# A change to a kernel

A Trainium2 kernel in raw Bass for eight cores. Each change is traced through the code before it is run; then its result is given, and at the end why.

## The inputs

From the reference program:

~~~python
kernel_name = 'mk_sandwich_d1_jaxref_1024_6b115f'
def setup_inputs(seed: int = 0):
    np.random.seed(seed)
    _w = jnp.asarray
    def _L0_attn_setup():
        import jax, jax.numpy as jnp
        import numpy as np
        N_HEADS = 16
        key = jax.random.key(seed)
        k_x, k_q, k_k, k_v, k_o = jax.random.split(key, 5)
        N, S, D = (8, 4096, 1024)
        scale = 0.02
        return {'x': jax.random.normal(k_x, (N, S, D), dtype=jnp.float32), 'Wq': jax.random.normal(k_q, (D, D), dtype=jnp.float32) * scale, 'Wk': jax.random.normal(k_k, (D, D), dtype=jnp.float32) * scale, 'Wv': jax.random.normal(k_v, (D, D), dtype=jnp.float32) * scale, 'Wo': jax.random.normal(k_o, (D, D), dtype=jnp.float32) * scale, 'bo': jnp.zeros((D,), dtype=jnp.float32)}
    _L0_attn_in = _L0_attn_setup()
    def _L0_ffn_setup():
        import jax, jax.numpy as jnp
        import numpy as np
        from jax import lax
        T, B, I, M, O = (256, 64, 1024, 1024, 1024)
        def _xavier(key, shape):
            fan_out, fan_in = shape
            limit = float(np.sqrt(6.0 / (fan_in + fan_out)))
            return jax.random.uniform(key, shape, jnp.float32, -limit, limit)
        key = jax.random.key(seed)
        ks = jax.random.split(key, 9)
        x = jax.random.normal(ks[0], (T, B, I), jnp.float32)
        return {'x': x, 'wf': _xavier(ks[1], (M, I)), 'uf': _xavier(ks[2], (M, M)), 'bf': jnp.zeros((M,), jnp.float32), 'wi': _xavier(ks[3], (M, I)), 'ui': _xavier(ks[4], (M, M)), 'bi': jnp.zeros((M,), jnp.float32), 'wc': _xavier(ks[5], (M, I)), 'uc': _xavier(ks[6], (M, M)), 'bc': jnp.zeros((M,), jnp.float32), 'wo': _xavier(ks[7], (O, I)), 'uo': _xavier(ks[8], (O, M)), 'bo': jnp.zeros((O,), jnp.float32), 'in_c': jnp.zeros((M,), jnp.float32)}
    _L0_ffn_in = _L0_ffn_setup()
    _d = {
        "L0_attn_x": _L0_attn_in["x"],
        "L0_attn_Wq": _L0_attn_in["Wq"],
        "L0_attn_Wk": _L0_attn_in["Wk"],
        "L0_attn_Wv": _L0_attn_in["Wv"],
        "L0_attn_Wo": _L0_attn_in["Wo"],
        "L0_attn_bo": _L0_attn_in["bo"],
        "L0_ffn_wf": _L0_ffn_in["wf"],
        "L0_ffn_uf": _L0_ffn_in["uf"],
        "L0_ffn_bf": _L0_ffn_in["bf"],
        "L0_ffn_wi": _L0_ffn_in["wi"],
        "L0_ffn_ui": _L0_ffn_in["ui"],
        "L0_ffn_bi": _L0_ffn_in["bi"],
        "L0_ffn_wc": _L0_ffn_in["wc"],
        "L0_ffn_uc": _L0_ffn_in["uc"],
        "L0_ffn_bc": _L0_ffn_in["bc"],
        "L0_ffn_wo": _L0_ffn_in["wo"],
        "L0_ffn_uo": _L0_ffn_in["uo"],
        "L0_ffn_bo": _L0_ffn_in["bo"],
        "L0_ffn_in_c": _L0_ffn_in["in_c"],
    }
    _x0 = _d["L0_attn_x"]
    _d["L0_attn_x"] = jax.random.normal(jax.random.fold_in(jax.random.key(seed), 1), (8, 4096, 1024), dtype=_x0.dtype)
    del _x0
    return _d
~~~

## The kernel

This version passes the check below. Parts that the changes do not touch are left out, as marked.

~~~python
import numpy as np
import ml_dtypes
import concourse.bass as bass
import concourse.mybir as mybir
from concourse.bass_utils import run_bass_kernel_spmd
F32 = mybir.dt.float32
BF16 = mybir.dt.bfloat16
AF = mybir.ActivationFunctionType
AL = mybir.AluOpType
AX = mybir.AxisListType.X
D = 1024
NB = 8
NT = 4
NCORES = 8
EPS = 1e-5
NG = 128
FW = ("wf", "uf", "wi", "ui", "wc", "uc", "wo2", "uo2")
def head_groups():
    return ([("V", 0, i // 2, i % 2) for i in range(8)]
            + [("K", 0, i // 2, i % 2) for i in range(8)]
            + [("Q", 0, i // 2, i % 2) for i in range(8)])
def slot_groups(G):
    if G >= NG:
        return {128: [("Z", 7, 2, 0), ("Z", 7, 2, 1)],
                130: [("Z", 7, 3, 0), ("Z", 7, 3, 1)]}.get(G, [])
    n, s = G // 16, G % 16
    out = []
    zt, zh = s // 4, s % 4
    if zh < 2:
        if zt < 2:
            if n > 0:
                out.append(("Z", n - 1, 2 + zt, zh))
        else:
            out.append(("Z", n, zt - 2, zh))
    if n < NB - 1:
        first = (s // 4) * 6 + (0, 1, 2, 4)[zh]
        for i in range(first, first + (1 if zh < 2 else 2)):
            if i < 8:
                out.append(("V", n + 1, i // 2, i % 2))
            elif i < 16:
                out.append(("K", n + 1, (i - 8) // 2, i % 2))
            else:
                out.append(("Q", n + 1, (i - 16) // 2, i % 2))
    return out
BIG = head_groups() + [k for G in range(NG + 3) for k in slot_groups(G)]
BN = {k: b for b, k in enumerate(BIG)}
ACT_CNT = []
DVE_CNT = []
# ... lines 49 to 51 left out
def hpos(hq):
    if hq < 16:
        return (hq // 4) * 4 + (hq + 2) % 4
    return hq
def hq_xw(v, half):
    return 4 * v + half if v < 4 else 16 + 2 * (v - 4) + half
def hq_cu(tt, half):
    return 4 * tt + 2 + half
def build():
    nc = bass.Bass("TRN2", target_bir_lowering=False)
    def din(name, shape, dt=F32):
        return nc.dram_tensor(name, shape, dt, kind="ExternalInput").ap()
    def dscr(name, shape, dt):
        return nc.dram_tensor(name, shape, dt, kind="Internal").ap()
    x_d = din("x", [32, 128, D])
    xr_d = din("xr", [32, 128, D])
    wq_d, wk_d, wv_d, wo_d = (din(n, [D, D]) for n in ("wqT", "wkT", "wvT", "woT"))
    bo_d = din("bo", [1, D])
    fw_d = [din(n + "T", [D, D]) for n in FW]
    bias_d = [din(n, [128, 8]) for n in ("bfv", "biv", "bcv", "incv")]
# ... lines 72 to 74 left out
    id_d = din("ident", [128, 128], BF16)
    out_d = nc.dram_tensor("out", [32, 128, D], F32, kind="ExternalOutput").ap()
    v_scr = dscr("v_scr", [32, 128, D], BF16)
# ... lines 78 to 81 left out
    BASE = 16512
    pos = [BASE]
    def region(size):
        o = pos[0]
        pos[0] += size
        assert pos[0] <= 229368
        return o
    def at(name, shape, dt, off):
        return nc.alloc_sbuf_tensor_at(name, shape, dt, offset=off)
    oWQ, oWK, oWV, oWO = (region(16384) for _ in range(4))
# ... lines 92 to 95 left out
    oVT = region(16384)
    oP = region(12288)
    oBO = region(4096)
    oXR = region(8192)
    oM = region(2048)
    wq, wk, wv, wo = (at(n, [128, 8192], BF16, o) for n, o in
                      (("wq", oWQ), ("wk", oWK), ("wv", oWV), ("wo", oWO)))
    qst = [at(f"qst{i}", [128, 8192], BF16, o) for i, o in enumerate((oQ0, oQ1))]
    kst = [at(f"kst{i}", [128, 8192], BF16, o) for i, o in enumerate((oK0, oK1))]
    xin = [at(f"xin{i}", [128, D], F32, oXZ + 4096 * i) for i in range(2)]
    zb = [at(f"zb{i}", [128, D], F32, oXZ + 8192 + 4096 * i) for i in range(2)]
    xln = [at(f"xln{i}", [128, D], BF16, oXLN + 2048 * i) for i in range(2)]
    xT = [at(f"xT{i}", [128, 4096], BF16, oXT + 8192 * i) for i in range(2)]
    vtok = [at(f"vtok{i}", [128, D], BF16, oVT + 2048 * i) for i in range(2)]
    vst = [at(f"vst{i}", [128, 16, 128], BF16, oVT + 4096 + 4096 * i) for i in range(3)]
    p32 = [at(f"p32_{i}", [128, 512], F32, oP + 2048 * i) for i in range(2)]
    pn = [at(f"pn{i}", [128, 512], BF16, oP + 4096 + 1024 * i) for i in range(2)]
    pt = [at(f"pt{i}", [128, 512], BF16, oP + 6144 + 1024 * i) for i in range(2)]
    zT = [at(f"zT{i}", [128, D], BF16, oP + 8192 + 2048 * i) for i in range(2)]
    bo_bc = at("bo_bc", [128, D], F32, oBO)
    xrb = [at(f"xrb{i}", [128, D], F32, oXR + 4096 * i) for i in range(2)]
    mo = [oM]
    def misc(name, shape, dt):
        n = shape[1] * (4 if dt is F32 else 2)
        o = mo[0]
        mo[0] += (n + 31) // 32 * 32
        assert mo[0] <= oM + 2048
        return at(name, shape, dt, o)
    ident = misc("ident_sb", [128, 128], BF16)
    bvec = [misc(f"bvec{i}", [128, 8], F32) for i in range(4)]
    hb = [misc(f"hb{i}", [128, 8], F32) for i in range(2)]
    c02 = misc("c02", [128, 8], F32)
    mhalf = misc("mhalf", [128, 1], F32)
    nm = [misc(f"nm{i}", [128, 4], F32) for i in range(2)]
    ls = [misc(f"ls{i}", [128, 4], F32) for i in range(2)]
    rl = [misc(f"rl{i}", [128, 4], F32) for i in range(2)]
    bst = [misc(f"bst{i}", [128, 12], F32) for i in range(2)]
    mv = [misc(f"mv{i}", [128, 2], F32) for i in range(2)]
    rs_ = [misc(f"rstd{i}", [128, 1], F32) for i in range(2)]
    bst1 = [misc(f"bst1_{i}", [128, 12], F32) for i in range(2)]
    mv1 = [misc(f"mv1_{i}", [128, 2], F32) for i in range(2)]
    rs1 = [misc(f"rstd1_{i}", [128, 1], F32) for i in range(2)]
    nmr1 = [misc(f"nmr1_{i}", [128, 1], F32) for i in range(2)]
    bst2 = [misc(f"bst2_{i}", [128, 12], F32) for i in range(2)]
    mv2 = [misc(f"mv2_{i}", [128, 2], F32) for i in range(2)]
    rs2 = [misc(f"rstd2_{i}", [128, 1], F32) for i in range(2)]
    fwt = [at(n, [128, 8192], BF16, o) for n, o in
           zip(FW, (oWV, oWK, oWQ, oQ0, oK0, oQ1, oK1, oXZ))]
    gat = [[at(f"{n}{i}", [128, 512], F32, oP + 6144 * i + 2048 * j)
            for j, n in enumerate(("tf", "ti", "tg"))] for i in range(2)]
    cst = at("cst", [128, 4096], F32, oWO)
    cbf = [at(f"cbf{i}", [128, 4096], BF16, oVT + 8192 * i) for i in range(2)]
    cu = [at(f"cu{i}", [128, D], F32, oWO + 4096 * i) for i in range(4)]
    hbuf = [at(f"hbuf{i}", [128, D], F32, oP + 4096 * i) for i in range(3)]
    h1 = [at(f"h1_{i}", [128, D], F32, (oQ0, oQ1, oK0)[i // 4] + 4096 * (i % 4))
          for i in range(12)]
    hx = {5: at("hx5", [128, 4096], BF16, oWV), 4: at("hx4", [128, 4096], BF16, oWV + 8192),
          3: at("hx3", [128, 4096], BF16, oWK), 2: at("hx2", [128, 4096], BF16, oWK + 8192),
          1: at("hx1", [128, 4096], BF16, oWQ), 0: at("hx0", [128, 4096], BF16, oWQ + 8192),
          7: xT[1], 6: xT[0]}
    def ps(name):
        return nc.alloc_psum_tensor(name, [128, 512], F32)
    big = [ps(f"ps_big{i}") for i in range(3)]
    psS = [ps(f"ps_s{i}") for i in range(2)]
    psO = [ps(f"ps_o{i}") for i in range(2)]
    psT = nc.alloc_psum_tensor("ps_t", [128, 1024], BF16)
    fbank = [big[0], big[1], big[2], psS[0]]
    hbank = [big[0], big[1], big[2], psS[0], psS[1], psO[0]]
    def sem(name):
        return nc.alloc_semaphore(name)
    d_x = [sem(f"d_x{i}") for i in range(2)]
    d_c = sem("d_c")
    d_w = {k: sem(f"d_w{k}") for k in "VKQZ"}
    d_vs = [sem(f"d_vs{i}") for i in range(2)]
    d_vl = [sem(f"d_vl{i}") for i in range(3)]
    d_zs = [sem(f"d_zs{i}") for i in range(2)]
    d_pre = [sem(f"d_pre{i}") for i in range(8)]
    d_fw = [sem(f"d_fw{i}") for i in range(8)]
    d_lz = [sem(f"d_lz{i}") for i in range(2)]
    d_x1 = [sem(f"d_x1_{i}") for i in range(2)]
    d_xs = [sem(f"d_xs{i}") for i in range(2)]
    d_b2 = sem("d_b2")
# ... lines 178 to 180 left out
    s_ms, s_cst = sem("s_ms"), sem("s_cst")
    s_bs, s_bn, s_rs, s_ap = sem("s_bs"), sem("s_bn"), sem("s_rs"), sem("s_ap")
    s_t1, s_t1e = sem("s_t1"), sem("s_t1e")
    s_big, e_act, e_dve = sem("s_big"), sem("e_act"), sem("e_dve")
    s_s, s_rm, s_exp, s_rc, s_nrm = (sem(n) for n in ("s_s", "s_rm", "s_exp", "s_rc", "s_nrm"))
    s_tr, s_pv, s_oe = sem("s_tr"), sem("s_pv"), sem("s_oe")
# ... lines 187 to 190 left out
    s_ve, p_ve1, p_ve2, h_ve = (sem(n) for n in ("s_ve", "p_ve1", "p_ve2", "h_ve"))
    s_mh = sem("s_mh")
    s_f, g_ev, s_A, s_B, s_S, s_cb = (sem(n) for n in ("s_f", "g_ev", "s_A", "s_B", "s_S", "s_cb"))
    s_h, h_ev, h_th, h_bs, h_bn = (sem(n) for n in ("s_h", "h_ev", "h_th", "h_bs", "h_bn"))
    h_r, h_m, h_ap, h_po = (sem(n) for n in ("h_r", "h_m", "h_ap", "h_po"))
    ZLAST = {u: BN[("Z", u // 4, u % 4, 1)] for u in range(32)}
    def tensor(t):
        def group(key):
            kind, n, i, half = key
            b = BN[key]
            bank = big[b % 3]
            if b >= 3:
                if BIG[b - 3][0] != "Z":
                    t.wait_ge(e_act, ACT_CNT[b - 3])
                if BIG[b - 3][0] != "V":
                    t.wait_ge(e_dve, DVE_CNT[b - 3])
            if kind == "V":
                if half == 0:
                    t.wait_ge(s_t1e, n * 4 + i + 1)
                    if n == 0 and i == 0:
                        t.wait_ge(d_w["V"], 16)
                for ft in range(8):
                    mm = t.matmul(bank[:], xT[n % 2][:, ft * 512 + i * 128:ft * 512 + (i + 1) * 128],
                                  wv[:, ft * D + half * 512:ft * D + half * 512 + 512],
                                  start=ft == 0, stop=ft == 7)
            elif kind in "KQ":
                w = wk if kind == "K" else wq
                if i == 0:
                    t.wait_ge(s_t1e, n * 4 + 2 * half + 2)
                    if n == 0 and half == 0:
                        t.wait_ge(d_w[kind], 16)
                for e in range(2):
                    c = 2 * i + e
                    for ft in range(8):
                        mm = t.matmul(bank[:, e * 256:(e + 1) * 256],
                                      w[:, ft * D + c * 128:ft * D + (c + 1) * 128],
                                      xT[n % 2][:, ft * 512 + half * 256:ft * 512 + half * 256 + 256],
                                      start=ft == 0, stop=ft == 7)
            else:
                u = n * 4 + i
                if half == 0:
                    t.wait_ge(s_oe, 2 * u + 2)
                    if u == 0:
                        t.wait_ge(d_w["Z"], 16)
                for ft in range(8):
                    mm = t.matmul(bank[:], zT[u % 2][:, ft * 128:(ft + 1) * 128],
                                  wo[:, ft * D + half * 512:ft * D + half * 512 + 512],
                                  start=ft == 0, stop=ft == 7)
            mm.then_inc(s_big, 1)
        def scores(G):
            n = G // 16
            if G % 16 == 0:
                t.wait_ge(e_act, ACT_CNT[BN[("Q", n, 3, 1)]])
                t.wait_ge(e_dve, DVE_CNT[BN[("Q", n, 3, 1)]])
            if G == 0:
                t.wait_ge(d_c, 16 * 10)
            if G >= 2:
                t.wait_ge(s_exp, G - 1)
            tt, uu = (G % 16) // 4, G % 4
            for par in range(2):
                for e in range(2):
                    pk = par * 2 + e
                    base = (tt * 128 + par * 64 + (2 * uu + e) * 8) * 16
                    mm = t.matmul(psS[G % 2][:, pk * 128:(pk + 1) * 128],
                                  qst[n % 2][0:72, base:base + 128],
# ... lines 256 to 258 left out
        def values(G):
# ... lines 260 to 262 left out
            if uu == 0:
                t.wait_ge(d_vl[u % 3], 32 * (u // 3 + 1))
            if G % 2 == 0 and k >= 2:
                t.wait_ge(s_oe, k - 1)
            for e in range(2):
# ... lines 268 to 270 left out
                                  vst[u % 3][:, par * 8 + a, :],
                                  pt[G % 2][:, (par * 2 + e) * 128:(par * 2 + e + 1) * 128],
                                  start=par == 0, stop=par == 1)
            mm.then_inc(s_pv, 1)
        def flip1(u):
            t.wait_ge(s_ap, u + 1)
            if u >= 1:
                t.wait_ge(s_t1e, u)
            if u == 0:
                t.wait_ge(d_c, 16 * 10)
            for ft in range(8):
                mm = t.transpose(psT[:, ft * 128:(ft + 1) * 128],
                                 xln[u % 2][:, ft * 128:(ft + 1) * 128], ident[:])
            mm.then_inc(s_t1, 1)
        def flip2(u):
            t.wait_ge(p_ap, u + 1)
            if u >= 1:
                t.wait_ge(p_t2e, u)
            else:
                t.wait_ge(s_t1e, 32)
            for ft in range(8):
                mm = t.transpose(psT[:, ft * 128:(ft + 1) * 128],
                                 xln[u % 2][:, ft * 128:(ft + 1) * 128], ident[:])
            mm.then_inc(p_t2, 1)
        for u in range(4):
            flip1(u)
        for i, key in enumerate(head_groups()):
            group(key)
            if i in (1, 3, 5, 7):
                flip1(4 + i // 2)
        for G in range(NG + 3):
            n, s = G // 16, G % 16
            gs = slot_groups(G)
            if len(gs) > 0:
                group(gs[0])
            if G < NG:
                scores(G)
            if len(gs) > 1:
                group(gs[1])
            if 2 <= G < NG + 2:
                values(G - 2)
            if G < NG and s % 4 == 3:
                if n < 6:
                    flip1((n + 2) * 4 + s // 4)
                elif n == 6:
                    flip2(s // 4)
# ... lines 317 to 356 left out
        def h_free(hq):
            if hq < 4:
                t.wait_ge(g_ev, 189 + hq)
            elif hq >= 6:
                t.wait_ge(h_ev, hpos(hq - 6) + 1)
# ... lines 362 to 387 left out
                                  start=m2 == 0, stop=m2 == 7)
                mm.then_inc(s_h, 1)
        for v in range(32):
            xw(v)
            if v < 4:
                cuo(v)
    def vector(v):
        def stats1(u):
            r = u % 2
            v.wait_ge(d_x[r], 16 * (u // 2 + 1))
            v.bn_stats(bst[r][:, 0:6], xin[r][:, 0:512])
            v.bn_stats(bst[r][:, 6:12], xin[r][:, 512:1024]).then_inc(s_bs, 1)
            v.wait_ge(s_bs, u + 1)
            v.bn_aggr(mv[r][:], bst[r][:]).then_inc(s_bn, 1)
        def apply1(u):
            r = u % 2
            v.wait_ge(s_rs, u + 1)
            if u >= 2:
                v.wait_ge(s_t1, u - 1)
            v.tensor_scalar(xln[r][:], xin[r][:], mv[r][:, 0:1], rs_[r][:],
                            AL.subtract, AL.mult).then_inc(s_ap, 1)
        def flip1_out(u):
            n, tt = u // 4, u % 4
            v.wait_ge(s_t1, u + 1)
            dst = xT[n % 2][:].rearrange("p (f t) -> p f t", f=8)[:, :, tt * 128:(tt + 1) * 128]
            v.tensor_copy(dst, psT[:].rearrange("p (f t) -> p f t", f=8)).then_inc(s_t1e, 1)
        def evict(key):
            kind, n, i, half = key
            b = BN[key]
            bank = big[b % 3]
            if kind == "V":
                return
            v.wait_ge(s_big, b + 1)
            if kind == "Z":
                u = n * 4 + i
                if half == 0 and u >= 2:
                    v.wait_ge(d_zs[u % 2], 16 * (u // 2))
                if u == 0:
                    v.wait_ge(d_c, 16 * 10)
                c = slice(half * 512, half * 512 + 512)
                v.tensor_tensor(zb[u % 2][:, c], bank[:], bo_bc[:, c],
                                AL.add).then_inc(e_dve, 1)
            else:
                st = kst if kind == "K" else qst
                dst = st[n % 2][0:64, :].rearrange("p (t h) -> p t h", h=16)[
                    :, half * 256:(half + 1) * 256, 8 + 2 * i:10 + 2 * i]
                src = bank[64:128, :].rearrange("p (c t) -> p t c", c=2)
                if kind == "K":
                    v.tensor_copy(dst, src).then_inc(e_dve, 1)
                else:
                    v.tensor_scalar(dst, src, 0.125, None, AL.mult).then_inc(e_dve, 1)
        def recip(G):
            v.wait_ge(s_exp, G + 1)
            v.reciprocal(rl[G % 2][:], ls[G % 2][:]).then_inc(s_rc, 1)
        def rowmax(G):
            v.wait_ge(s_s, G + 1)
            v.reduce_max(nm[G % 2][:], psS[G % 2][:].rearrange("p (k c) -> p k c", k=4),
                         axis=AX, negate=True).then_inc(s_rm, 1)
        def ptrans(G):
            v.wait_ge(s_nrm, G + 1)
            if G >= 2:
                v.wait_ge(s_pv, G - 1)
            v.transpose(pt[G % 2][:], pn[G % 2][:]).then_inc(s_tr, 1)
        def post_stats(u):
            r = u % 2
            v.wait_ge(d_lz[r], 32 * (u // 2 + 1))
            v.bn_stats(bst1[r][:, 0:6], xin[r][:, 0:512])
            v.bn_stats(bst1[r][:, 6:12], xin[r][:, 512:1024]).then_inc(p_bs1, 1)
            v.wait_ge(p_bs1, u + 1)
            v.bn_aggr(mv1[r][:], bst1[r][:]).then_inc(p_bn1, 1)
        def post_x1(u):
            r = u % 2
            v.wait_ge(p_n1, u + 1)
            v.tensor_tensor(xrb[r][:], xrb[r][:], xin[r][:], AL.add).then_inc(p_x1, 1)
            v.wait_ge(p_x1, u + 1)
            v.bn_stats(bst2[r][:, 0:6], xrb[r][:, 0:512])
            v.bn_stats(bst2[r][:, 6:12], xrb[r][:, 512:1024]).then_inc(p_bs2, 1)
            v.wait_ge(p_bs2, u + 1)
            v.bn_aggr(mv2[r][:], bst2[r][:]).then_inc(p_bn2, 1)
        def post_apply(u):
            r = u % 2
            v.wait_ge(p_r2, u + 1)
            if u >= 2:
                v.wait_ge(p_t2, u - 1)
            else:
                v.wait_ge(s_t1, 31 + u)
            v.tensor_scalar(xln[r][:], xrb[r][:], mv2[r][:, 0:1], rs2[r][:],
                            AL.subtract, AL.mult).then_inc(p_ap, 1)
        def flip2_out(u):
            n, tt = u // 4, u % 4
            v.wait_ge(p_t2, u + 1)
            if tt == 0 and n >= 2:
                v.wait_ge(d_xs[n % 2], 16 * (n // 2))
            dst = xT[n % 2][:].rearrange("p (f t) -> p f t", f=8)[:, :, tt * 128:(tt + 1) * 128]
            v.tensor_copy(dst, psT[:].rearrange("p (f t) -> p f t", f=8)).then_inc(p_t2e, 1)
        stats1(0)
        for u in range(8):
            if u < 7:
                stats1(u + 1)
            apply1(u)
            if u >= 1:
                flip1_out(u - 1)
        flip1_out(7)
        v.wait_ge(d_c, 16 * 10)
        v.tensor_scalar(hb[0][:], bvec[0][:], 0.5, None, AL.mult)
        v.tensor_scalar(hb[1][:], bvec[1][:], 0.5, None, AL.mult)
        v.tensor_scalar(c02[:], bvec[3][:], 2.0, None, AL.mult).then_inc(s_cst, 1)
        for key in head_groups():
            evict(key)
        for G in range(NG + 3):
            n, s = G // 16, G % 16
            gs = slot_groups(G)
            if 1 <= G <= NG:
                recip(G - 1)
            if len(gs) > 0:
                evict(gs[0])
            if G < NG:
                rowmax(G)
            if 1 <= G <= NG:
                ptrans(G - 1)
            if len(gs) > 1:
                evict(gs[1])
            if G < NG:
                tt = s // 4
                if n < 6:
                    u = (n + 2) * 4 + tt
                    if s % 4 == 0:
                        if u > 8:
                            flip1_out(u - 1)
                        stats1(u)
                    elif s % 4 == 2:
# ... lines 519 to 534 left out
        v.tensor_copy(cbf[0][:].rearrange("p (m t) -> p m t", m=8),
                      bvec[3][:].unsqueeze(2).to_broadcast([128, 8, 512])).then_inc(s_c0, 1)
        for n in range(NB):
            for k in range(24):
                if k % 3 == 2:
# ... lines 540 to 542 left out
                    S_ = cst[:, mt * 512:(mt + 1) * 512]
# ... lines 544 to 571 left out
        def h_add(w):
            for half in range(2):
                hq = hq_xw(w, half)
                c = slice(half * 512, half * 512 + 512)
                v.wait_ge(s_h, hq + 1)
                if half == 0 and w >= 3:
                    v.wait_ge(h_po, w - 2)
                v.tensor_tensor(hbuf[w % 3][:, c], hbank[hq % 6][:], cu[w % 4][:, c],
                                AL.add).then_inc(h_ev, 1)
        def h_stats(w):
            r = w % 2
            v.wait_ge(h_th, w + 1)
            v.bn_stats(bst[r][:, 0:6], hbuf[w % 3][:, 0:512])
            v.bn_stats(bst[r][:, 6:12], hbuf[w % 3][:, 512:1024]).then_inc(h_bs, 1)
            v.wait_ge(h_bs, w + 1)
            v.bn_aggr(mv[r][:], bst[r][:]).then_inc(h_bn, 1)
        v.wait_ge(s_cb, 64)
        v.wait_ge(d_b2, 16)
        for w in range(32):
            if w < 4:
                for half in range(2):
                    hq = hq_cu(w, half)
                    c = slice(half * 512, half * 512 + 512)
                    v.wait_ge(s_h, hq + 1)
                    v.tensor_tensor(cu[w][:, c], hbank[hq % 6][:], bo_bc[:, c],
                                    AL.add).then_inc(h_ev, 1)
                v.wait_ge(h_ev, 4 * w + 2)
# ... lines 599 to 602 left out
    def scalar(a):
        def evict(key):
            kind, n, i, half = key
            b = BN[key]
            bank = big[b % 3]
            if kind == "Z":
                return
            a.wait_ge(s_big, b + 1)
            if kind == "V":
                u = n * 4 + i
                if half == 0 and u >= 2:
                    a.wait_ge(d_vs[u % 2], 16 * (u // 2))
                a.copy(vtok[u % 2][:, half * 512:half * 512 + 512], bank[:]).then_inc(e_act, 1)
            else:
                st = kst if kind == "K" else qst
                dst = st[n % 2][0:64, :].rearrange("p (t h) -> p t h", h=16)[
                    :, half * 256:(half + 1) * 256, 2 * i:2 * i + 2]
                a.activation(dst, bank[0:64, :].rearrange("p (c t) -> p t c", c=2), AF.Copy,
                             scale=1.0 if kind == "K" else 0.125).then_inc(e_act, 1)
        def exps(G):
            a.wait_ge(s_rm, G + 1)
            if G >= 2:
                a.wait_ge(s_nrm, G - 1)
            for pk in range(4):
                c = slice(pk * 128, (pk + 1) * 128)
                ex = a.activation(p32[G % 2][:, c], psS[G % 2][:, c], AF.Exp,
                                  bias=nm[G % 2][:, pk:pk + 1],
                                  accum_out=ls[G % 2][:, pk:pk + 1])
            ex.then_inc(s_exp, 1)
        def oevict(k):
            u, half = k // 2, k % 2
            a.wait_ge(s_pv, 2 * k + 2)
            if half == 0 and u >= 2:
                a.wait_ge(s_big, ZLAST[u - 2] + 1)
            dst = zT[u % 2][:].rearrange("p (t a q) -> p a t q", t=8, a=8)[:, half * 4:half * 4 + 4]
            a.copy(dst, psO[k % 2][:].rearrange("p (a t q) -> p a t q", a=4, t=8)).then_inc(s_oe, 1)
        def post_norm(u):
            r = u % 2
            a.wait_ge(p_m1, u + 1)
            a.activation(xin[r][:], xin[r][:], AF.Identity, bias=nmr1[r][:],
                         scale=rs1[r][:]).then_inc(p_n1, 1)
        for key in head_groups():
            evict(key)
        for G in range(NG + 3):
            n, s = G // 16, G % 16
            gs = slot_groups(G)
            if len(gs) > 0:
                evict(gs[0])
            if G < NG:
                exps(G)
            if len(gs) > 1:
                evict(gs[1])
            if n == 6 and G < NG and s % 4 == 0:
                post_norm(s // 4)
            if 2 <= G < NG + 2 and G % 2 == 1:
                oevict((G - 2) // 2)
        a.wait_ge(s_cst, 1)
        for n in range(NB):
            for k in range(24):
# ... lines 662 to 670 left out
                if gi < 2:
                    a.activation(gat[i % 2][gi][:], fbank[q % 4][:], AF.Tanh,
                                 bias=hb[gi][:, mt:mt + 1], scale=0.5).then_inc(g_ev, 1)
                else:
                    a.activation(gat[i % 2][2][:], fbank[q % 4][:], AF.Tanh,
                                 bias=bvec[2][:, mt:mt + 1]).then_inc(g_ev, 1)
                if n < NB - 1 and k % 5 == 1 and k < 20:
                    post_norm((n + 1) * 4 + k // 5)
        def h_apply(w):
            a.wait_ge(h_m, w + 1)
            a.activation(hbuf[w % 3][:], hbuf[w % 3][:], AF.Identity, bias=nmr1[w % 2][:],
                         scale=rs1[w % 2][:]).then_inc(h_ap, 1)
        for w in range(32):
            a.wait_ge(h_ev, hpos(hq_xw(w, 1)) + 1)
            a.activation(hbuf[w % 3][:], hbuf[w % 3][:], AF.Tanh).then_inc(h_th, 1)
            if w >= 1:
                h_apply(w - 1)
        h_apply(31)
    def gpsimd(g):
        for kind, dst, src in (("V", wv, wv_d), ("K", wk, wk_d), ("Q", wq, wq_d), ("Z", wo, wo_d)):
            g.dma_start(out=dst[:].rearrange("p (f m) -> p f m", f=8),
                        in_=src.rearrange("(f p) m -> p f m", p=128)).then_inc(d_w[kind], 16)
        g.memset(mhalf[:], -0.5).then_inc(s_mh, 1)
        g.wait_ge(s_mh, 1)
        for i in range(3):
            mem = g.memset(vst[i][:], 0.0)
        mem.then_inc(s_ms, 1)
        def rstd1(u):
            r = u % 2
            g.wait_ge(s_bn, u + 1)
            if u >= 2:
                g.wait_ge(s_ap, u - 1)
            g.tensor_scalar(rs_[r][:], mv[r][:, 1:2], EPS, None, AL.add).then_inc(s_ve, 1)
            g.wait_ge(s_ve, u + 1)
            g.tensor_tensor(rs_[r][:], rs_[r][:], mhalf[:], AL.pow).then_inc(s_rs, 1)
        def normp(G):
            g.wait_ge(s_rc, G + 1)
            if G >= 2:
                g.wait_ge(s_tr, G - 1)
            for pk in range(4):
                c = slice(pk * 128, (pk + 1) * 128)
                op = g.tensor_scalar(pn[G % 2][:, c], p32[G % 2][:, c], rl[G % 2][:, pk:pk + 1],
                                     1.0, AL.mult, AL.mult)
            op.then_inc(s_nrm, 1)
        def post_r1(u):
            r = u % 2
            g.wait_ge(p_bn1, u + 1)
            g.tensor_scalar(rs1[r][:], mv1[r][:, 1:2], EPS, None, AL.add).then_inc(p_ve1, 1)
            g.wait_ge(p_ve1, u + 1)
            g.tensor_tensor(rs1[r][:], rs1[r][:], mhalf[:], AL.pow).then_inc(p_r1, 1)
            g.wait_ge(p_r1, u + 1)
            g.tensor_scalar(nmr1[r][:], mv1[r][:, 0:1], rs1[r][:], -1.0,
                            AL.mult, AL.mult).then_inc(p_m1, 1)
        def post_r2(u):
            r = u % 2
            g.wait_ge(p_bn2, u + 1)
            g.tensor_scalar(rs2[r][:], mv2[r][:, 1:2], EPS, None, AL.add).then_inc(p_ve2, 1)
            g.wait_ge(p_ve2, u + 1)
            g.tensor_tensor(rs2[r][:], rs2[r][:], mhalf[:], AL.pow).then_inc(p_r2, 1)
        def precast(i):
            w, q = i // 4, i % 4
            g.dma_start(out=fw_scr[w].rearrange("p (f m) -> p f m", f=8)[:, 2 * q:2 * q + 2, :],
                        in_=fw_d[w].rearrange("(f p) m -> p f m", p=128)[:, 2 * q:2 * q + 2, :]
                        ).then_inc(d_pre[w], 16)
        for u in range(8):
            rstd1(u)
        for G in range(NG + 3):
# ... lines 738 to 754 left out
        def h_rstd(w):
            r = w % 2
            g.wait_ge(h_bn, w + 1)
            if w >= 2:
                g.wait_ge(h_ap, w - 1)
            g.tensor_scalar(rs1[r][:], mv[r][:, 1:2], EPS, None, AL.add).then_inc(h_ve, 1)
            g.wait_ge(h_ve, w + 1)
            g.tensor_tensor(rs1[r][:], rs1[r][:], mhalf[:], AL.pow).then_inc(h_r, 1)
            g.wait_ge(h_r, w + 1)
            g.tensor_scalar(nmr1[r][:], mv[r][:, 0:1], rs1[r][:], -1.0,
                            AL.mult, AL.mult).then_inc(h_m, 1)
        def h_out(w):
            g.wait_ge(h_ap, w + 1)
            g.wait_ge(d_h1[w % 12], 16 * (w // 12 + 1))
            g.tensor_tensor(h1[w % 12][:], h1[w % 12][:], hbuf[w % 3][:], AL.add).then_inc(h_po, 1)
        for w in range(32):
            h_rstd(w)
            if w >= 1:
                h_out(w - 1)
        h_out(31)
    def sync(s):
        def xload(u):
            if u >= 2:
                s.wait_ge(s_ap, u - 1)
            s.dma_start(out=xin[u % 2][:], in_=x_d[u]).then_inc(d_x[u % 2], 16)
        def vstore(u):
            s.wait_ge(e_act, ACT_CNT[BN[("V", u // 4, u % 4, 1)]])
            s.dma_start(out=v_scr[u], in_=vtok[u % 2][:]).then_inc(d_vs[u % 2], 16)
        def vload(u):
            s.wait_ge(d_vs[u % 2], 16 * (u // 2 + 1))
            if u < 3:
                s.wait_ge(s_ms, 1)
            else:
                s.wait_ge(s_pv, 4 * (u - 3) + 4)
            for par in range(2):
                src = bass.AP(tensor=v_scr.tensor, offset=u * 131072 + par * 65536,
                              ap=[[64, 128], [8192, 8], [1, 64]])
                s.dma_start(out=vst[u % 3][:, par * 8:par * 8 + 8, par * 64:par * 64 + 64],
                            in_=src).then_inc(d_vl[u % 3], 16)
        def zstore(u):
            s.wait_ge(e_dve, DVE_CNT[ZLAST[u]])
            s.dma_start(out=z_scr[u], in_=zb[u % 2][:]).then_inc(d_zs[u % 2], 16)
        def fload(w):
            s.wait_ge(d_pre[w], 64)
            s.dma_start(out=fwt[w][:], in_=fw_scr[w]).then_inc(d_fw[w], 16)
        def post_load(u):
            r = u % 2
            s.wait_ge(d_zs[r], 16 * (u // 2 + 1))
            if u < 2:
                s.wait_ge(s_ap, 32)
            else:
                s.wait_ge(p_x1, u - 1)
            s.dma_start(out=xin[r][:], in_=z_scr[u]).then_inc(d_lz[r], 16)
            if u >= 2:
                s.wait_ge(d_x1[r], 16 * (u // 2))
                s.wait_ge(p_ap, u - 1)
            s.dma_start(out=xrb[r][:], in_=xr_d[u]).then_inc(d_lz[r], 16)
        def post_store(u):
            s.wait_ge(p_x1, u + 1)
            s.dma_start(out=x1_scr[u], in_=xrb[u % 2][:]).then_inc(d_x1[u % 2], 16)
        def xs_store(n):
            s.wait_ge(p_t2e, 4 * n + 4)
            s.dma_start(out=xs_scr[n], in_=xT[n % 2][:]).then_inc(d_xs[n % 2], 16)
        xload(0)
        xload(1)
        s.dma_start(out=ident[:], in_=id_d).then_inc(d_c, 16)
        for i in range(2):
            s.dma_start(out=qst[i][64:72, :], in_=mq_d).then_inc(d_c, 16)
            s.dma_start(out=kst[i][64:72, :], in_=mk_d).then_inc(d_c, 16)
        for i in range(4):
            s.dma_start(out=bvec[i][:], in_=bias_d[i]).then_inc(d_c, 16)
        s.dma_start(out=bo_bc[:], in_=bass.AP(tensor=bo_d.tensor, offset=0,
                                              ap=[[0, 128], [1, D]])).then_inc(d_c, 16)
        for u in range(2, 10):
            xload(u)
        for u in range(4):
            vstore(u)
            if u < 3:
                vload(u)
        for G in range(NG + 3):
            n, sl = G // 16, G % 16
            if G < NG:
                if n < 6 and sl % 4 == 2 and (n + 2) * 4 + sl // 4 + 2 < 32:
                    xload((n + 2) * 4 + sl // 4 + 2)
                if n < 7 and sl in (1, 2, 3, 5):
                    vstore((n + 1) * 4 + (1, 2, 3, 5).index(sl))
                if (G + 6) % 4 == 0 and 3 <= (G + 6) // 4 < 32:
                    vload((G + 6) // 4)
            for key in slot_groups(G):
                if key[0] == "Z" and key[3] == 1:
                    zstore(key[1] * 4 + key[2])
            if n == 6:
                if sl == 0:
                    post_load(0)
                    post_load(1)
                elif sl % 4 == 1:
                    post_store(sl // 4)
                elif sl % 4 == 3 and sl // 4 < 2:
                    post_load(sl // 4 + 2)
                if sl == 6:
# ... lines 855 to 871 left out
        s.dma_start(out=bo_bc[:], in_=bass.AP(tensor=bo2_d.tensor, offset=0,
                                              ap=[[0, 128], [1, D]])).then_inc(d_b2, 16)
        for n in range(NB - 1):
            for tt in range(4):
# ... lines 876 to 888 left out
        def h1_load(w):
            n, tt = 7 - w // 4, w % 4
            if w >= 12:
                s.wait_ge(d_ho[w % 12], 16 * (w // 12))
            else:
                s.wait_ge(d_x1[(n * 4 + tt) % 2], 16 * 16)
            s.dma_start(out=h1[w % 12][:], in_=x1_scr[n * 4 + tt]).then_inc(d_h1[w % 12], 16)
        def hx_load(n):
            s.wait_ge(d_xs[n % 2], 16 * 3)
            s.dma_start(out=hx[n][:], in_=xs_scr[n]).then_inc(d_hx[n], 16)
# ... lines 899 to 926 left out
_CACHE = {}
HEADS = np.concatenate([np.arange(0, 16, 2), np.arange(1, 16, 2)])
def _rows_for_core(j):
    tt, a, q = np.meshgrid(np.arange(4), np.arange(8), HEADS, indexing="ij")
    return (256 * q + 32 * j + 8 * tt + a).reshape(-1)
def kernel(L0_attn_x, L0_attn_Wq, L0_attn_Wk, L0_attn_Wv, L0_attn_Wo,
# ... lines 933 to 937 left out
    TT = lambda a: np.ascontiguousarray(np.asarray(a, f32).T)
# ... lines 939 to 969 left out
~~~

## The check

Each version is built for the chip and then run in the instruction-level simulator with its race detector on. The run must end, and the outputs must be finite and agree with the reference within bounds. A version can fail by a data race, a semaphore race, a deadlock, NaN or inf, wrong values, a read of memory that it has not written, or a refusal by the build. The simulator fills memory that was never written with NaN and refuses most reads of bytes that still belong to an earlier tile.

## Change 1, to the kernel above

~~~diff
--- before.py
+++ after.py
@@ -16,7 +16,7 @@
 NG = 128
 FW = ("wf", "uf", "wi", "ui", "wc", "uc", "wo2", "uo2")
 def head_groups():
-    return ([("V", 0, i // 2, i % 2) for i in range(8)]
+    return ([("V", 0, i % 4, i // 4) for i in range(8)]
             + [("K", 0, i // 2, i % 2) for i in range(8)]
             + [("Q", 0, i // 2, i % 2) for i in range(8)])
 def slot_groups(G):
@@ -108,6 +108,8 @@
     xT = [at(f"xT{i}", [128, 4096], BF16, oXT + 8192 * i) for i in range(2)]
     vtok = [at(f"vtok{i}", [128, D], BF16, oVT + 2048 * i) for i in range(2)]
     vst = [at(f"vst{i}", [128, 16, 128], BF16, oVT + 4096 + 4096 * i) for i in range(3)]
+    vhead = [at(f"vhead{i}", [128, D], BF16, oP + 2048 * i) for i in range(4)]
+    xhead = [xin[0], xin[1], zb[0], zb[1]]
     p32 = [at(f"p32_{i}", [128, 512], F32, oP + 2048 * i) for i in range(2)]
     pn = [at(f"pn{i}", [128, 512], BF16, oP + 4096 + 1024 * i) for i in range(2)]
     pt = [at(f"pt{i}", [128, 512], BF16, oP + 6144 + 1024 * i) for i in range(2)]
@@ -165,7 +167,10 @@
         return nc.alloc_semaphore(name)
     d_x = [sem(f"d_x{i}") for i in range(2)]
     d_c = sem("d_c")
-    d_w = {k: sem(f"d_w{k}") for k in "VKQZ"}
+    d_xh = [sem(f"d_xh{i}") for i in range(4)]
+    d_vh = sem("d_vh")
+    d_id, d_b = sem("d_id"), sem("d_b")
+    d_w = {k: sem(f"d_w{k}") for k in ("V0", "V1", "K0", "K1", "Q0", "Q1", "Z")}
     d_vs = [sem(f"d_vs{i}") for i in range(2)]
     d_vl = [sem(f"d_vl{i}") for i in range(3)]
     d_zs = [sem(f"d_zs{i}") for i in range(2)]
@@ -207,8 +212,8 @@
             if kind == "V":
                 if half == 0:
                     t.wait_ge(s_t1e, n * 4 + i + 1)
-                    if n == 0 and i == 0:
-                        t.wait_ge(d_w["V"], 16)
+                if n == 0 and i == 0:
+                    t.wait_ge(d_w[f"V{half}"], 16)
                 for ft in range(8):
                     mm = t.matmul(bank[:], xT[n % 2][:, ft * 512 + i * 128:ft * 512 + (i + 1) * 128],
                                   wv[:, ft * D + half * 512:ft * D + half * 512 + 512],
@@ -217,8 +222,8 @@
                 w = wk if kind == "K" else wq
                 if i == 0:
                     t.wait_ge(s_t1e, n * 4 + 2 * half + 2)
-                    if n == 0 and half == 0:
-                        t.wait_ge(d_w[kind], 16)
+                if n == 0 and half == 0 and i % 2 == 0:
+                    t.wait_ge(d_w[f"{kind}{i // 2}"], 16)
                 for e in range(2):
                     c = 2 * i + e
                     for ft in range(8):
@@ -243,7 +248,7 @@
                 t.wait_ge(e_act, ACT_CNT[BN[("Q", n, 3, 1)]])
                 t.wait_ge(e_dve, DVE_CNT[BN[("Q", n, 3, 1)]])
             if G == 0:
-                t.wait_ge(d_c, 16 * 10)
+                t.wait_ge(d_c, 16 * 4)
             if G >= 2:
                 t.wait_ge(s_exp, G - 1)
             tt, uu = (G % 16) // 4, G % 4
@@ -277,7 +282,7 @@
             if u >= 1:
                 t.wait_ge(s_t1e, u)
             if u == 0:
-                t.wait_ge(d_c, 16 * 10)
+                t.wait_ge(d_id, 16)
             for ft in range(8):
                 mm = t.transpose(psT[:, ft * 128:(ft + 1) * 128],
                                  xln[u % 2][:, ft * 128:(ft + 1) * 128], ident[:])
@@ -296,8 +301,8 @@
             flip1(u)
         for i, key in enumerate(head_groups()):
             group(key)
-            if i in (1, 3, 5, 7):
-                flip1(4 + i // 2)
+            if key[0] == "Q" and i % 2 == 1:
+                flip1(4 + (i - 16) // 2)
         for G in range(NG + 3):
             n, s = G // 16, G % 16
             gs = slot_groups(G)
@@ -394,9 +399,13 @@
     def vector(v):
         def stats1(u):
             r = u % 2
-            v.wait_ge(d_x[r], 16 * (u // 2 + 1))
-            v.bn_stats(bst[r][:, 0:6], xin[r][:, 0:512])
-            v.bn_stats(bst[r][:, 6:12], xin[r][:, 512:1024]).then_inc(s_bs, 1)
+            xi = xhead[u % 4] if u < 8 else xin[r]
+            if u < 8:
+                v.wait_ge(d_xh[u % 4], 16 * (u // 4 + 1))
+            else:
+                v.wait_ge(d_x[r], 16 * (u // 2 - 3))
+            v.bn_stats(bst[r][:, 0:6], xi[:, 0:512])
+            v.bn_stats(bst[r][:, 6:12], xi[:, 512:1024]).then_inc(s_bs, 1)
             v.wait_ge(s_bs, u + 1)
             v.bn_aggr(mv[r][:], bst[r][:]).then_inc(s_bn, 1)
         def apply1(u):
@@ -404,7 +413,8 @@
             v.wait_ge(s_rs, u + 1)
             if u >= 2:
                 v.wait_ge(s_t1, u - 1)
-            v.tensor_scalar(xln[r][:], xin[r][:], mv[r][:, 0:1], rs_[r][:],
+            xi = xhead[u % 4] if u < 8 else xin[r]
+            v.tensor_scalar(xln[r][:], xi[:], mv[r][:, 0:1], rs_[r][:],
                             AL.subtract, AL.mult).then_inc(s_ap, 1)
         def flip1_out(u):
             n, tt = u // 4, u % 4
@@ -423,7 +433,7 @@
                 if half == 0 and u >= 2:
                     v.wait_ge(d_zs[u % 2], 16 * (u // 2))
                 if u == 0:
-                    v.wait_ge(d_c, 16 * 10)
+                    v.wait_ge(d_b, 16 * 5)
                 c = slice(half * 512, half * 512 + 512)
                 v.tensor_tensor(zb[u % 2][:, c], bank[:], bo_bc[:, c],
                                 AL.add).then_inc(e_dve, 1)
@@ -481,19 +491,25 @@
             dst = xT[n % 2][:].rearrange("p (f t) -> p f t", f=8)[:, :, tt * 128:(tt + 1) * 128]
             v.tensor_copy(dst, psT[:].rearrange("p (f t) -> p f t", f=8)).then_inc(p_t2e, 1)
         stats1(0)
-        for u in range(8):
-            if u < 7:
+        for u in range(4):
+            if u < 3:
                 stats1(u + 1)
             apply1(u)
             if u >= 1:
                 flip1_out(u - 1)
+        flip1_out(3)
+        for i, key in enumerate(head_groups()):
+            evict(key)
+            if key[0] == "K" and i % 2 == 1:
+                stats1(4 + (i - 8) // 2)
+                apply1(4 + (i - 8) // 2)
+            if key[0] == "Q" and i % 2 == 0 and i > 16:
+                flip1_out(3 + (i - 16) // 2)
         flip1_out(7)
-        v.wait_ge(d_c, 16 * 10)
+        v.wait_ge(d_b, 16 * 5)
         v.tensor_scalar(hb[0][:], bvec[0][:], 0.5, None, AL.mult)
         v.tensor_scalar(hb[1][:], bvec[1][:], 0.5, None, AL.mult)
         v.tensor_scalar(c02[:], bvec[3][:], 2.0, None, AL.mult).then_inc(s_cst, 1)
-        for key in head_groups():
-            evict(key)
         for G in range(NG + 3):
             n, s = G // 16, G % 16
             gs = slot_groups(G)
@@ -610,9 +626,10 @@
             a.wait_ge(s_big, b + 1)
             if kind == "V":
                 u = n * 4 + i
-                if half == 0 and u >= 2:
-                    a.wait_ge(d_vs[u % 2], 16 * (u // 2))
-                a.copy(vtok[u % 2][:, half * 512:half * 512 + 512], bank[:]).then_inc(e_act, 1)
+                if half == 0 and u >= 6:
+                    a.wait_ge(d_vs[u % 2], 16 * (u // 2 - 2))
+                vt = vhead[u] if u < 4 else vtok[u % 2]
+                a.copy(vt[:, half * 512:half * 512 + 512], bank[:]).then_inc(e_act, 1)
             else:
                 st = kst if kind == "K" else qst
                 dst = st[n % 2][0:64, :].rearrange("p (t h) -> p t h", h=16)[
@@ -621,6 +638,8 @@
                              scale=1.0 if kind == "K" else 0.125).then_inc(e_act, 1)
         def exps(G):
             a.wait_ge(s_rm, G + 1)
+            if G == 0:
+                a.wait_ge(d_vh, 16 * 4)
             if G >= 2:
                 a.wait_ge(s_nrm, G - 1)
             for pk in range(4):
@@ -641,6 +660,8 @@
             a.wait_ge(p_m1, u + 1)
             a.activation(xin[r][:], xin[r][:], AF.Identity, bias=nmr1[r][:],
                          scale=rs1[r][:]).then_inc(p_n1, 1)
+        a.wait_ge(s_mh, 1)
+        a.activation(rl[0][:, 0:1], mhalf[:], AF.Exp)
         for key in head_groups():
             evict(key)
         for G in range(NG + 3):
@@ -687,9 +708,13 @@
                 h_apply(w - 1)
         h_apply(31)
     def gpsimd(g):
-        for kind, dst, src in (("V", wv, wv_d), ("K", wk, wk_d), ("Q", wq, wq_d), ("Z", wo, wo_d)):
-            g.dma_start(out=dst[:].rearrange("p (f m) -> p f m", f=8),
-                        in_=src.rearrange("(f p) m -> p f m", p=128)).then_inc(d_w[kind], 16)
+        for kind, dst, src in (("V", wv, wv_d), ("K", wk, wk_d), ("Q", wq, wq_d)):
+            for c in range(2):
+                g.dma_start(out=dst[:].rearrange("p (f m) -> p f m", f=8)[:, :, c * 512:c * 512 + 512],
+                            in_=src.rearrange("(f p) m -> p f m", p=128)[:, :, c * 512:c * 512 + 512]
+                            ).then_inc(d_w[f"{kind}{c}"], 16)
+        g.dma_start(out=wo[:].rearrange("p (f m) -> p f m", f=8),
+                    in_=wo_d.rearrange("(f p) m -> p f m", p=128)).then_inc(d_w["Z"], 16)
         g.memset(mhalf[:], -0.5).then_inc(s_mh, 1)
         g.wait_ge(s_mh, 1)
         for i in range(3):
@@ -774,14 +799,23 @@
         h_out(31)
     def sync(s):
         def xload(u):
-            if u >= 2:
-                s.wait_ge(s_ap, u - 1)
+            s.wait_ge(s_ap, u - 1)
             s.dma_start(out=xin[u % 2][:], in_=x_d[u]).then_inc(d_x[u % 2], 16)
+        def xload_head(u):
+            if u >= 4:
+                s.wait_ge(s_ap, u - 3)
+            s.dma_start(out=xhead[u % 4][:], in_=x_d[u]).then_inc(d_xh[u % 4], 16)
         def vstore(u):
             s.wait_ge(e_act, ACT_CNT[BN[("V", u // 4, u % 4, 1)]])
-            s.dma_start(out=v_scr[u], in_=vtok[u % 2][:]).then_inc(d_vs[u % 2], 16)
+            if u < 4:
+                s.dma_start(out=v_scr[u], in_=vhead[u][:]).then_inc(d_vh, 16)
+            else:
+                s.dma_start(out=v_scr[u], in_=vtok[u % 2][:]).then_inc(d_vs[u % 2], 16)
         def vload(u):
-            s.wait_ge(d_vs[u % 2], 16 * (u // 2 + 1))
+            if u < 4:
+                s.wait_ge(d_vh, 16 * 4)
+            else:
+                s.wait_ge(d_vs[u % 2], 16 * (u // 2 - 1))
             if u < 3:
                 s.wait_ge(s_ms, 1)
             else:
@@ -815,22 +849,22 @@
         def xs_store(n):
             s.wait_ge(p_t2e, 4 * n + 4)
             s.dma_start(out=xs_scr[n], in_=xT[n % 2][:]).then_inc(d_xs[n % 2], 16)
-        xload(0)
-        xload(1)
-        s.dma_start(out=ident[:], in_=id_d).then_inc(d_c, 16)
+        s.dma_start(out=ident[:], in_=id_d).then_inc(d_id, 16)
+        for u in range(8):
+            xload_head(u)
         for i in range(2):
             s.dma_start(out=qst[i][64:72, :], in_=mq_d).then_inc(d_c, 16)
             s.dma_start(out=kst[i][64:72, :], in_=mk_d).then_inc(d_c, 16)
-        for i in range(4):
-            s.dma_start(out=bvec[i][:], in_=bias_d[i]).then_inc(d_c, 16)
-        s.dma_start(out=bo_bc[:], in_=bass.AP(tensor=bo_d.tensor, offset=0,
-                                              ap=[[0, 128], [1, D]])).then_inc(d_c, 16)
-        for u in range(2, 10):
-            xload(u)
         for u in range(4):
             vstore(u)
-            if u < 3:
-                vload(u)
+        for u in range(3):
+            vload(u)
+        for i in range(4):
+            s.dma_start(out=bvec[i][:], in_=bias_d[i]).then_inc(d_b, 16)
+        s.dma_start(out=bo_bc[:], in_=bass.AP(tensor=bo_d.tensor, offset=0,
+                                              ap=[[0, 128], [1, D]])).then_inc(d_b, 16)
+        for u in range(8, 10):
+            xload(u)
         for G in range(NG + 3):
             n, sl = G // 16, G % 16
             if G < NG:
~~~

### Trace

1. The diff, in its order.
 - `head_groups`: V keys become half-major, `("V", 0, i % 4, i // 4)`.
 - `vhead[0..3]`: new bf16 [128,1024] names at `oP + 2048*i`; `xhead` lists `xin[0], xin[1], zb[0], zb[1]`.
 - Semaphores: `d_xh[4]`, `d_vh`, `d_id`, `d_b`; `d_w` goes from four keys to seven.
 - Tensor: V/K/Q wait per weight half; `scores` waits `d_c` 64; `flip1(0)` waits `d_id`; flips 4 to 7 move from the V groups to the odd Q groups.
 - Vector: `stats1`/`apply1` read `xhead` for u < 8; the Z evict and the constants wait `d_b` 80; the head is reordered, mixing evicts, stats, applies and flip copies.
 - Scalar: V evicts go to `vhead` for u < 4; `exps(0)` waits `d_vh` 64; a dummy Exp writes `rl[0][:, 0:1]`.
 - GpSimd: weight loads of V, K and Q are split by column half.
 - Sync: `xload_head`, and new orders and counts for `vstore`, `vload` and the constants.

2. Do the half-major V keys keep the bank ring sound? BIG positions: b = 0..3 are V half 0 for i = 0..3, b = 4..7 are half 1, 8..15 are K, 16..23 are Q. `bank = big[b % 3]` and both counters are indexed through BN, so they follow the new order. Line 49 to 51 fills `ACT_CNT`/`DVE_CNT` and is left out, but `vstore` waits `ACT_CNT[BN[("V", ..., 1)]]` before it reads the copied half, and `zstore` does likewise with `DVE_CNT[ZLAST[u]]`; the count must therefore include b's own evict. `s_t1e` is waited at half 0 only, and every half 0 precedes its half 1. Sound.

3. Weight halves. V half h reads columns `half*512` to `half*512+512`, the columns of load c = h; the waits on V0 (b = 0) and V1 (b = 4) come first. K and Q: i = 0,1 gives c = 0..3, columns 0 to 511; i = 2,3 gives 512 to 1023. The wait is `half == 0 and i % 2 == 0` on `f"{kind}{i // 2}"`, so it precedes each half's first read. Each semaphore takes one DMA. The f32 to bf16 cast still goes through GpSimd, as the Trainium skill's DMA page requires.

4. Does `vhead` collide with its aliases? Bytes from oP: vhead0 covers `p32[0]`, vhead1 `p32[1]`, vhead2 both `pn`, vhead3 both `pt`. The first writer of p32 is `exps(0)`, after `d_vh` reaches 64, i.e. all four stores have landed. `pn` follows through s_exp, s_rc; `pt` follows through s_nrm. `vtok` u = 6 waits `16*(6//2-2)` = 16 on `d_vs[0]`, the store of u = 4. These counts agree.

5. `xhead` slots. `xload_head(4)` waits s_ap ≥ 1, the apply that read slot 0; load 7 waits s_ap ≥ 4. `stats1(4)` waits `d_xh[0]` 32, `stats1(0)` waits 16. `xload(8)` waits s_ap ≥ 7, past apply 4 on `xin[0]`; `stats1(8)` waits `16*(4-3)` = 16 on `d_x[0]`. The zb halves are first overwritten by vector's own Z evicts, after applies 6 and 7 in program order. No overlap appears.

6. The constants and the dummy Exp. `d_c` now counts four mask DMAs, 64; `d_b` counts four bvec plus bo_bc, 80; `ident` has its own. The dummy reads `mhalf` after s_mh and writes `rl[0]`, which `recip(0)` overwrites only after s_exp from a later instruction on ScalarE, whose queue the Trainium skill's PSUM page calls strict FIFO. All three are covered.

7. The moved flips against the moved applies: does any apply need a flip that comes later? The waits are:
 - vector: `apply1(u)`: `if u >= 2: v.wait_ge(s_t1, u - 1)`.
 - tensor: `flip1(u)` ends `mm.then_inc(s_t1, 1)`, and is issued for u = 4 to 7 at `if key[0] == "Q" and i % 2 == 1: flip1(4 + (i - 16) // 2)`.
 Here i is the index over all 24 keys, so flips 4, 5, 6, 7 follow groups 17, 19, 21, 23. Before any Q group's flip, s_t1 is 4 (flips 0 to 3).

8. Vector's first loop by hand: u = 0..3 runs stats 0 to 3 and applies 0 to 3; apply 2 needs s_t1 ≥ 1, apply 3 needs 2; flip copies 0 to 2, then `flip1_out(3)` gives s_t1e = 4. Tensor's `flip1(3)` needs s_ap 4 and s_t1e 3. Both progress. Sync's `xload_head(7)` passes at s_ap 4.

9. Vector's head loop by hand. V keys return at once. i = 8: evict. i = 9: evict, `stats1(4)`, `apply1(4)` needs s_t1 ≥ 3, held value 4, passes. i = 11: `apply1(5)` needs s_t1 ≥ 4, passes exactly. i = 13: evict(13), then `stats1(6)`; its load waits s_ap ≥ 3, and has landed in time. Then `apply1(6)` needs s_t1 ≥ 5. That fifth increment is `flip1(4)`, after group 17 on tensor.

10. Can tensor reach `flip1(4)` while vector stands in `apply1(6)`? group(16) reuses the bank of b = 13 and needs its evict: done. group(17) has b - 3 = 14, a K key, so `BIG[b - 3][0] != "V"` and it waits `e_dve >= DVE_CNT[14]`. K evicts on vector number 8..14, so DVE_CNT[14] is 7. Vector has issued evicts 8 to 13, e_dve = 6; evict(14) stands after `apply1(6)` in vector's program. So vector waits s_t1 5, tensor waits e_dve 7, and each supplies the other's increment later in its own order.

11. Could anything else supply either increment? s_t1 is incremented in `flip1` on tensor alone among the printed lines, and tensor's remaining code lies behind the stuck wait; the left-out parts of tensor lie after the head as well. e_dve comes from vector's `evict`, behind its wait. GpSimd reaches `rstd1(6)`, since it waits only s_bn 7 and s_ap 5; scalar evicts 14 and 15 and then waits s_big. Neither touches the two counters. In the old order flip 4 followed the V group at i = 1 and vector ran applies before any evict, which is why the same `s_t1` wait was met there. The cycle holds on every schedule.

12. Is there a race or build fault ahead of this? Added names add no SBUF space, since they alias existing regions; the operands are an ordinary ACT Exp and ordinary DMAs. The bank waits of step 2 and the weight waits of step 3 hold, and steps 4 to 6 found every alias ordered. Nothing is met earlier.

13. Weighing: buffers, counts and weight halves all close. The only fault is the cycle between vector's `apply1(6)` at i = 13 and tensor's group 17, certain and early in the head, with no timing involved. The forecast is a hang in which the run does not end.

Verdict before the run: it deadlocks (chance of passing: 3 in 100).

### Result

The version deadlocked.

~~~text
DeadlockException: Deadlock detected!
simulate(): machine quiescent with 5 timeline(s) still parked — deadlock:
  Core 0: DVE waits for PE, PE waits for DVE.
  Core 0: DVE is stuck at I-9810 (EventSemaphore, just before kernel.py:417): s_t1 (Sem183) is 4 and must be >= 5. PE I-467 (Matmult, kernel.py:287) would add 1, but comes 27 instructions after I-440, where PE is stuck; 27 more instructions would add to it.
  Core 0: PE is stuck at I-440 (EventSemaphore, just before kernel.py:230): e_dve (Sem187) is 6 and must be >= 7. DVE I-9813 (TensorCopy, kernel.py:446) would add 1, but comes 3 instructions after I-9810, where DVE is stuck; 185 more instructions would add to it.
  Core 0: PL is stuck at I-14990 (EventSemaphore, just before kernel.py:728): s_bn (Sem180) is 7 and must be >= 8. DVE I-9820 (BNStatsAggregate, kernel.py:410) would add 1, but comes 10 instructions after I-9810, where DVE is stuck; 24 more instructions would add to it.
  Core 0: SP is stuck at I-16595 (EventSemaphore, just before kernel.py:803): s_ap (Sem182) is 6 and must be >= 7. DVE I-9811 (TensorScalarPtr, kernel.py:417) would add 1, but comes 1 instruction after I-9810, where DVE is stuck; 25 more instructions would add to it.
  Core 0: ACT is stuck at I-12877 (EventSemaphore, just before kernel.py:637): s_big (Sem185) is 17 and must be >= 18. PE I-457 (Matmult, kernel.py:230) would add 1, but comes 17 instructions after I-440, where PE is stuck; 238 more instructions would add to it.
~~~

## Trying a fix

Step 10 found it: DVE's `s_t1` 4 against 5 is `apply1(6)`, and PE's `e_dve` 6 against 7 is group 17. PL, SP and ACT wait behind those two. The repair needs K evicts free of applies 6 and 7, with the moved flips kept.

~~~diff
--- before.py
+++ after.py
@@ -503,7 +503,10 @@
             if key[0] == "K" and i % 2 == 1:
                 stats1(4 + (i - 8) // 2)
-                apply1(4 + (i - 8) // 2)
+                if i < 12:
+                    apply1(4 + (i - 8) // 2)
             if key[0] == "Q" and i % 2 == 0 and i > 16:
                 flip1_out(3 + (i - 16) // 2)
+                if i < 22:
+                    apply1(5 + (i - 16) // 2)
         flip1_out(7)
         v.wait_ge(d_b, 16 * 5)
~~~

Evicts 14 to 17 now follow without an `s_t1` wait. Applies 6 and 7 stand behind `flip1_out(4)` and `flip1_out(5)`, which already need `s_t1` 5 and 6, and ahead of the flips that need `s_ap` 7 and 8. Statistics 6 and 7 still come after applies 4 and 5, so the two `mv` slots hold. The risk left is a fault in the slot loop or in left-out lines that the early hang hid; the printed counts close. Chance of passing: 88 in 100.

The patched version passed the check.

The pass confirms that the head now ends and that the later counts, the aliases and the dummy Exp into `rl[0]` hold in the simulator; the patched version was not run on a chip. It cures the cycle and keeps the moved flips and the `xhead` loads. It gives up applies 6 and 7 among the K evicts. The moves of applies 6 and 7 were not tested apart.

## Why change 1 failed

The rule comes from the code: each engine meets its waits in program order, so a wait must not stand ahead of the evict that its own producer needs through bank reuse. Before the change, vector ran every head apply before any evict, and flips 4 to 7 followed V groups, whose bank waits need no vector evict. A chip would hang too; the Trainium skill's page on debugging hangs lists unsatisfiable waits as a cause.

The trace in hindsight. The forecast was right, by the true cause. Steps 7 to 10 decided it. Step 11 is false in one place: "scalar evicts 14 and 15 and then waits s_big" stops too early. Group 16 has completed, so scalar also evicts 16 and parks on group 17. The cycle is unaffected. Step 5's "The zb halves are first overwritten by vector's own Z evicts" is false as well: head loads 6 and 7 overwrite them first, ordered by `s_ap` 3 and 4.

Step 13's "The only fault" is too strong: `apply1(7)` at i = 15 needs `s_t1` 6, which `flip1(5)` supplies only after group 19, and group 19 waits for evict 16, which stands behind `apply1(7)`. A second cycle of the same kind lay behind the first, and the patched version moves that apply too.

Step 2 and the value 7 in step 10 rested on the left-out lines that fill `ACT_CNT` and `DVE_CNT`; the message settles the value 7. The ordering of the dummy Exp in step 6 was not reached in the failing run, which stops before `recip(0)`; the patched version keeps the write into `rl[0]` and passes.

To carry over. When work is moved between two engines' in-order loops, pair each moved producer with its consumer by loop index. Then check that no wait before the producer, a bank-reuse wait among them, needs an increment which the consumer's engine issues only after its own wait.
